# A change to a kernel

A Trainium2 kernel in raw Bass. Each change is traced through the code before it is run; then its result is given, and at the end why.

## The inputs

From the reference program:

~~~python
kernel_name = 'mk_conv_preact_d4_conv_nchw64_r2_3c5e35'
~~~

The reference program's inputs, by name, type and shape:

~~~text
x: float32 [4, 32, 32, 32]
L0_conv_W1: float32 [288, 32]
L0_conv_W2: float32 [2592, 32]
L0_conv_bias_w: float32 [32, 1, 1]
L1_conv_weight: float32 [32, 32, 3, 3]
L1_conv_bias: float32 [32]
L2_conv_W_in: float32 [32, 32]
L2_conv_b_in: float32 [32]
L2_conv_Wq: float32 [4, 32, 32, 3, 3]
L2_conv_Wk: float32 [4, 32, 32, 3, 3]
L2_conv_Wv: float32 [4, 32, 32, 3, 3]
L2_conv_Wproj: float32 [4, 4, 32, 32]
L2_conv_b_gates: float32 [4, 32]
L2_conv_W_out: float32 [32, 32]
L2_conv_b_out: float32 [32]
L3_conv_weights1: float32 [32, 32, 32, 32]
~~~

## The kernel

This version passes the check below. Parts that the changes do not touch are left out, as marked.

~~~python
from contextlib import ExitStack
import numpy as np
import concourse.bass as bass
from concourse import mybir
F32 = mybir.dt.float32
BF16 = mybir.dt.bfloat16
I32 = mybir.dt.int32
F32R = mybir.dt.float32r
ACT = mybir.ActivationFunctionType
ALU = mybir.AluOpType
AX = mybir.AxisListType
P = 128
B, C, H, W = 4, 32, 32, 32
HW = H * W
HALF = HW // 2
WP = W + 2
NP = WP * WP
XPW = NP + 76
EPS = 1e-5
LINEAR = None
MAPS = [LINEAR, (0, 0), (0, 1), (1, 0), (1, 1), (1, -1), (2, 0), (0, 2), (1, 2), (1, -2), (2, 1), (2, -1), (2, 2), (2, -2)]
N_MAPS = len(MAPS)
PLANE = 386
TOP = 18 * WP
CUTS = ((0, TOP), (TOP, NP))
COL_TILES = 4
def tap_pair(d, py, px):
    dy, dx = d or (0, 0)
    qy, qx = py + dy, px + dx
    if not (0 <= qy <= 2 and 0 <= qx <= 2):
        return None
    return py * 3 + px, qy * 3 + qx
PAIRS = [(m, py, px) for m, d in enumerate(MAPS) for py in range(3) for px in range(3) if tap_pair(d, py, px)]
N_KEPT = 45
assert len(PAIRS) == 9 + N_KEPT
ROUNDS = [PAIRS[i:i + COL_TILES] for i in range(0, len(PAIRS), COL_TILES)]
VOLTERRA_SCALE = float(np.float32(1.0 / np.sqrt(N_KEPT)))
HEADS, HC = 4, 8
G = B * HEADS
KH = H - 2
KEYS = KH * KH
KHALF = KEYS // 2
DT = KEYS // P
KREST = KEYS - DT * P
KDIFF = KEYS
KW = KEYS + KHALF
K_RANGES = (slice(0, KHALF), slice(KDIFF, KW), slice(KHALF, KEYS))
PARTS = 2
HALF_TILES = HALF // P
SLOTS = G // 2
ROW_TILE = P // 2
STACK = PARTS * PARTS * HC
M_ROW = STACK + 1
MAX_ROWS = STACK + 1
S_ROWS = M_ROW + PARTS
ROWS_OF_MAX = HEADS * HALF_TILES
EXP_UNITS = HEADS * DT + 1
PRING = 8
GATES = (0, 2, 3)
SCORE_RING = (0, 1, 2)
MAX_RING = (3, 4, 5, 6)
O_RING = (7,)
XIN_BANKS = (0, 1, 2, 6, 3, 4, 5, 7)
PIECES = (slice(0, HALF), slice(HALF, HALF + HALF // 2), slice(HALF + HALF // 2, HW))
GATE_BANKS = ((3, 4, 5), (3, 4, 5), (0, 1, 2))
OUT_BANKS = (4, 7, 6)
MODES = 32
KG = MODES // 4
FIRST_AHEAD = 16
BLOCKS_PER_STEP = 4.5
STEP = 's0 X s1 X s2 X V s3 X'
REST_STEP = 's0 X V'
MOVED = 4
REPLICAS = [(what, j, n, engine) for j in range(2)
            for what, n, engine in (("k", 0, "act"), ("q", 0, "dve"), ("k", 1, "act"), ("k", 2, "dve"))]
ORDER_OF_MAX = [(2 * j + u) * HALF_TILES + qt for j in range(2) for qt in range(HALF_TILES) for u in range(2)]
WINDOW_AT = {(2, 5): "mean", (2, 9): "value", (2, 13): "gate"}
PAIRED = (0, 3, 6)
INTERLEAVE = True
MODE_STAGES = [(k2, lh) for k2 in range(2) for lh in range(2)]
POOL_MODES = 2
WM_PIECES = 4
WM_COLS = KG * MODES * C // WM_PIECES
def attention_plan():
    stream, i = [], 0
    def put(kind, *rest):
        nonlocal i
        stream.append((kind, i, *rest))
        i += 1
    for r in REPLICAS[:4]:
        put("replica", *r)
    group = []
    for s in range(2 * B):
        for p, a in enumerate(ORDER_OF_MAX):
            if s == 0 and p == 4:
                for r in REPLICAS[4:]:
                    put("replica", *r)
            kinds = ("diff", "first") if s < 1 or p % 8 in PAIRED else ("first", "second")
            group.append([("max", s, a, kind) for kind in kinds])
            if p % 2:
                for items in (zip(*group) if INTERLEAVE else group):
                    for item in items:
                        put(*item)
                group = []
            if (s, p) in WINDOW_AT:
                put("window", WINDOW_AT[(s, p)])
        stream.append(("split", s))
        put("turn", s)
    for at in [at for at, item in enumerate(stream) if item[0] == "turn"]:
        n = min(MOVED, len(stream) - 1 - at)
        moved = stream[at + 1:at + 1 + n] + [stream[at]]
        numbers = sorted(item[1] for item in moved)
        stream[at:at + 1 + n] = [(item[0], k, *item[2:]) for item, k in zip(moved, numbers)]
    plan = []
    def take(n):
        while n > 0 and stream:
            item = stream.pop(0)
            plan.append(item)
            if item[0] != "split":
                n -= 1
    early = [("conv", "q", 1, px) for px in range(3)] + [("qsplit",)]
    early += [("conv", "v", e, px) for e in range(2) for px in range(3)] + [("vcopy",), ("vt", 0), ("vt", 1)]
    take(4 + 2)
    for item in early:
        plan.append(item)
        take(2)
    take(len(REPLICAS) + 2 * ROWS_OF_MAX + 1 + FIRST_AHEAD - 6 - 2 * len(early))
    due, prev, later, step = 0.0, None, [], 0
    for s in range(2 * B):
        for t in range(DT + 1):
            pattern = (STEP if t < DT else REST_STEP).split()
            n0 = s * EXP_UNITS + t * HEADS
            due += BLOCKS_PER_STEP * (1.0 if t < DT else 0.6)
            taken = places = 0
            for what in pattern:
                if what[0] == "s":
                    plan.append(("score", n0 + int(what[1])))
                elif what[0] == "V":
                    if prev:
                        plan.append(("values", *prev, what[1:]))
                else:
                    places += 1
                    k = int(due * places / pattern.count("X") + 1e-6)
                    take(k - taken)
                    taken = max(taken, k)
            due -= taken
            if prev and prev[1] == DT:
                later += [(step, ("read", prev[0])), (step + 1, ("write", prev[0]))]
                if prev[0] == 2 * B - 2:
                    later += [(step + 1, ("gates", 0)), (step + 2, ("cell", 0)), (step + 3, ("hidden", 0)),
                              (step + 4, ("out", 0))]
            plan += [item for at, item in later if at <= step]
            later = [(at, item) for at, item in later if at > step]
            prev = (s, t)
            step += 1
    plan += [("values", *prev, "")] + [item for _, item in later]
    plan += [("read", prev[0]), ("write", prev[0])]
    plan += [("gates", 1), ("cell", 1), ("gates", 2), ("hidden", 1), ("cell", 2), ("out", 1), ("hidden", 2),
             ("out", 2)]
    assert not stream
    return plan
CONSTS = {}
def _place(names):
    at = 0
    for name, n in names:
        CONSTS[name] = (at, n)
        at += n
    return at
N_FIRST = _place([("l0w", len(PAIRS) * 32), ("l0bias", 1)])
N_CONST = N_FIRST
for _name, _n in [("l1w", 3 * 32), ("bsel", 32), ("dmask", B), ("l1bias", 1), ("win", P), ("bin", 1), ("qkv", 3 * 3 * 32),
                  ("v2w", 9 * 32), ("proj", 3 * 32), ("proj2", 3 * 32), ("ones", P), ("gbias", 3), ("wout", P),
                  ("bout", 1), ("selk", 2 * PARTS * P), ("selq", 2 * PARTS * P), ("ident", P),
                  ("hmask", 2 * HEADS), ("srows", 1), ("mrows", 1), ("jsum", 32), ("mt", P), ("mrt", P), ("mnt", P), ("mt_back", P),
                  ("mnt_back", P)]:
    CONSTS[_name] = (N_CONST, _n)
    N_CONST += _n
def build(nc, x, consts, wmodes, out):
    ctx = ExitStack()
    with ctx:
        def sb(name, shape, dt=F32):
            return ctx.enter_context(nc.sbuf_tensor(name, shape, dt))
        def sem(name):
            return ctx.enter_context(nc.semaphore(name))
        xa = sb("xa", [P, HW])
        xb = sb("xb", [P, HW])
        xc = sb("xc", [P, HW])
        xp = sb("xp", [P, XPW])
        base_c = nc.sbuf_base
        cst = sb("cst", [P, N_CONST])
        stats = sb("stats", [P, 12])
        small = sb("small", [P, 16])
        base_a = nc.sbuf_base
        arena_a = sb("arena_a", [P, G * HALF + SLOTS * KW])
        base_b = nc.sbuf_base
        arena_b = sb("arena_b", [P, PRING * HALF + B * HW + KG * MODES * C])
        vt = sb("vt", [P, DT, G, 32])
        vrest = sb("vrest", [P, B, P])
        ot = sb("ot", [P, 2, HALF])
        on = sb("on", [P, 2, HALF])
        rden = sb("rden", [P, 2, 16])
        relus = sb("relus", [P, 3, KHALF])
        sums = sb("sums", [P, 2, KHALF], BF16)
        ident_r = sb("ident_r", [P, P], F32R)
        mx = sb("mx", [P, ROWS_OF_MAX, 2])
        negm = sb("negm", [P, ROWS_OF_MAX])
        wsum = sb("wsum", [P, 3, H])
        win9 = sb("win9", [P, 2, 9])
        a2 = sb("a2", [P, 1])
        gb = sb("gb", [P, 3])
        zeros = sb("zeros", [P, 512], BF16)
        def c_(name, r0=0, r1=P):
            at, n = CONSTS[name]
            return cst[r0:r1, at:at + n]
        maps = arena_a[:, 0:N_MAPS * NP].rearrange("p (m n) -> p m n", n=NP)
        def over(base, name, words, shape):
            return nc.alloc_sbuf_tensor_at(name, [P] + shape, F32R, offset=base + 4 * words)[:]
        qst = over(base_a, "qst", 0, [2, SLOTS, HALF])
        kst = over(base_a, "kst", G * HALF, [SLOTS, KW])
        krest = over(base_c, "krest", 0, [SLOTS, P])
        mcols = over(base_c, "mcols", SLOTS * P + 3 * P, [P])
        mt_sb = over(base_c, "mt_sb", SLOTS * P + 4 * P, [P])[0:2 * ROWS_OF_MAX]
        assert SLOTS * P + 5 * P <= CONSTS["l0bias"][0]
        qst_f, kst_f, mt_f = (r.bitcast(F32) for r in (qst, kst, mt_sb))
        TMP = G * HALF
        l1s = cst[0:96, SLOTS * P:SLOTS * P + 3 * P].rearrange("p (s m) -> p s m", s=3)
        xm = arena_a[:, 0:8192].rearrange("p (n m) -> p n m", m=64)
        tmp3 = arena_a[:, TMP:TMP + 6 * HW].rearrange("p (t n) -> p t n", n=HW)
        l0q = arena_b[:, 8192:8192 + B * HW].rearrange("p (b n) -> p b n", b=B)
        l0t = arena_b[:, 8192 + B * HW:8192 + (B + 1) * HW]
        xst = arena_b[:, 0:B * H * WP].rearrange("p (b n) -> p b n", b=B)
        at = B * H * WP
        vs = arena_b[:, at:at + KEYS]
        at += KEYS
        k_first = arena_b[:, at:at + KHALF]
        k_diff = arena_b[:, at + KHALF:at + 2 * KHALF]
        assert at + 2 * KHALF <= 8192 - KW
        kparts = over(base_b, "kparts", 8192, [PARTS, KW + 2])
        qparts = over(base_b, "qparts", 8192 + PARTS * (KW + 2), [PARTS, HW])
        at = 8192 + PARTS * (KW + 2) + PARTS * HW
        planes = arena_b[:, at:at + 3 * PLANE]
        at += 3 * PLANE
        at += -at % 8
        at += -at % 8
        select = over(base_b, "select", at, [2, 2, PARTS, P])
        assert at + 4 * PARTS * P <= 16384
        pattern_f = arena_b[0:1 + PARTS, 8192 - KW:8192]
        kparts_f, qparts_f = kparts.bitcast(F32), qparts.bitcast(F32)
        probs = arena_b[:, 0:PRING * HALF].rearrange("p (s n) -> p s n", n=HALF)
        attn = arena_b[:, PRING * HALF:PRING * HALF + B * HW].rearrange("p (b n) -> p b n", b=B)
        wm = arena_b[:, PRING * HALF + B * HW:]
        y1 = arena_b[:, 0:4 * HW]
        z1 = arena_b[:, 4 * HW:6 * HW]
        ps = ctx.enter_context(nc.psum_tensor("ps", [P, 8, 512], F32))
        def banks(i, n=2):
            return ps[:, i:i + n, :].rearrange("p a n -> p (a n)")
        q_dram = nc.dram_tensor("q_scratch", [PARTS, 2, HC, G, HALF], F32, kind="Internal").ap()
        k_dram = nc.dram_tensor("k_scratch", [PARTS, HC, G, KW], F32, kind="Internal").ap()
        x_loaded = [sem("x_loaded0"), sem("x_loaded1")]
        first_loaded = sem("first_loaded")
        consts_loaded = sem("consts_loaded")
# ... lines 262 to 354 left out
        def interior(ap):
            return ap[:, WP + 1:WP + 1 + 32 * WP].rearrange("p (y x) -> p y x", x=WP)[:, :, 0:W]
        def window(image, py, px, y0, ny, nx):
            rows = image[:, (y0 + py) * WP:(y0 + py + ny) * WP].rearrange("p (y x) -> p y x", x=WP)
            return rows[:, :, px:px + nx]
        plan = attention_plan()
        def block_bank(i):
            return MAX_RING[i % len(MAX_RING)]
# ... lines 363 to 369 left out
        for item in plan:
            if item[0] == "split":
                split_after[item[1]] = vector_reads
            elif item[0] in ("window", "turn") or (item[0] == "max" and item[4] != "diff"):
                vector_reads += 1
                blocks_read[item[1]] = (max_read, vector_reads)
# ... lines 376 to 395 left out
        for item in plan:
            if item[0] == "max" and item[3] == 0:
                first_kind.setdefault(item[2], item[4])
        turn_of = {item[2]: item[1] for item in plan if item[0] == "turn"}
        def piece_bank(bank, p):
            return ps[:, bank, 0:PIECES[p].stop - PIECES[p].start]
        def first_of_pair(i):
            return partner[i]
        def mode_part(engine, k2, lh, g, part):
            rows = slice(32 * g, 32 * g + 32)
            half = slice(lh * MODES, (lh + 1) * MODES)
            dst = xm[rows].rearrange("p (jh k l) (jl m) -> p jh k (l jl) m", jh=2, k=2, jl=2)[
                :, :, k2, half, 8 * g + 4 * part:8 * g + 4 * part + 4]
            v = tmp3[rows, 4, :].rearrange("p (jh k n b) -> p jh k n b", jh=2, k=2, b=B)[:, :, k2, half]
            u = tmp3[rows, 3, :].rearrange("p (jh k n b) -> p jh k n b", jh=2, k=2, b=B)[:, :, k2, half]
            return engine.tensor_tensor(dst, v, u, ALU.subtract if part else ALU.add)
        def xin_bank(n):
            return ps[0:96, XIN_BANKS[n], :].rearrange("p (y x) -> p y x", x=W)
        def xin_slot(n):
            e, b = divmod(n, B)
            return xst[0:96, b, 16 * e * WP:16 * (e + 1) * WP].rearrange("p (y x) -> p y x", x=WP)[:, :, 1:1 + W]
        @block.sync
        def _(sp):
# ... lines 419 to 431 left out
            for u in range(2):
                r0 = ROW_TILE * u + STACK
                sp.dma_start(qst_f.rearrange("p e s n -> p (e s n)")[r0:r0 + 32, 2 * HALF:].rearrange(
                    "p (a n) -> p a n", n=zero_words), zeros[r0:r0 + 32, :].bitcast(F32).unsqueeze(1).to_broadcast(
                        [32, (G - 2) * 2, zero_words])).then_inc(pattern_in, 16)
            def stack_k(i, s0, s1):
                for u in range(2):
                    for v in range(PARTS):
                        r0 = ROW_TILE * u + PARTS * HC * v
                        src = k_dram.rearrange("t c (s u) n -> u (t c) s n", u=2)[u][:, s0:s1]
                        sp.dma_start(kst_f[r0:r0 + PARTS * HC, s0:s1, :], src).then_inc(k_in[i], 16)
            def stack_q(i, e, s0, s1):
                for u in range(2):
                    for v in range(PARTS):
                        src = q_dram[v, e].rearrange("c (s u) n -> u c s n", u=2)[u][:, s0:s1]
                        for t in range(PARTS):
                            r0 = ROW_TILE * u + HC * (PARTS * v + t)
                            sp.dma_start(qst_f[r0:r0 + HC, e, s0:s1, :], src).then_inc(q_in[i], 16)
            sp.wait_ge(k_high, 3)
            sp.dma_start(k_dram[0].rearrange("c g n -> g c n"), kparts_f[:, 0, 0:KW]).then_inc(kd_written, 16)
# ... lines 452 to 470 left out
            for k in range(WM_PIECES):
                cols = slice(k * WM_COLS, (k + 1) * WM_COLS)
                sp.wait_ge(m_in, 2 * 16 * (k + 1))
                sp.dma_start(wm[:, cols], wmodes[:, cols]).then_inc(wm_loaded, 16)
            for e in range(2):
                half = slice(e * HALF, (e + 1) * HALF)
# ... lines 477 to 480 left out
        def _(pool):
# ... lines 482 to 487 left out
            def rsqrt(n):
                pool.wait_ge(var_ready, n + 1)
                nc.gpsimd.tensor_tensor(small[:, 3:4], small[:, 2:3], minus_half[:], ALU.pow).then_inc(rsqrt_done, 1)
                pool.wait_ge(rsqrt_done, n + 1)
# ... lines 492 to 527 left out
            def rest_tiles(b):
                for u in range(2):
                    r = slice(ROW_TILE * u, ROW_TILE * u + S_ROWS)
                    nc.gpsimd.tensor_tensor(
                        krest[r, 2 * b:2 * b + 2, :].rearrange("p s (h k) -> p s h k", h=HEADS)[:, :, :, 0:KREST],
                        kst[r, 2 * b:2 * b + 2, DT * P:KEYS].unsqueeze(2).to_broadcast([S_ROWS, 2, HEADS, KREST]),
                        c_("hmask", r.start, r.stop).rearrange("p (s h) -> p s h", s=2).unsqueeze(3).to_broadcast(
                            [S_ROWS, 2, HEADS, KREST]), ALU.mult).then_inc(rest_ready, 1)
                rests[0] += 2
                pool.wait_ge(rest_ready, rests[0])
# ... lines 538 to 541 left out
            for item in plan:
                if item[0] == "turn":
# ... lines 544 to 551 left out
                    if 1 <= s < B:
                        pool.wait_ge(k_in[min(s, 2) - 1], 4 * 16)
                        rest_tiles(s)
                elif item[0] == "read" and item[1] < 2 * B - 1:
                    n = item[1]
                    pool.wait_ge(o_summed, n + 1)
# ... lines 558 to 574 left out
        def _(act):
            act.wait_ge(padded, 1)
            for n0, n1 in CUTS:
                nc.scalar.activation(maps[:, 0, n0:n1], xp[:, n0:n1], ACT.Copy).then_inc(act_map, 1)
                nc.scalar.activation(maps[:, 1, n0:n1], xp[:, n0:n1], ACT.Square, scale=VOLTERRA_SCALE ** 0.5
                                     ).then_inc(act_map, 1)
            for e in range(2):
# ... lines 582 to 603 left out
            for item in plan:
                if item[0] == "score":
                    n = item[1]
                    act.wait_ge(scored, n + 1)
                    if n >= PRING:
                        old_half, old = divmod(n - PRING, EXP_UNITS)
                        act.wait_ge(pv_done, old_half * (DT + 1) + old // HEADS + 1)
                    nc.scalar.activation(probs[:, n % PRING, :], ps[:, SCORE_RING[n % len(SCORE_RING)], :], ACT.Exp).then_inc(expd, 1)
                elif item[0] == "max" and item[4] == "diff":
                    i = item[1]
                    d = diffs.index(i)
# ... lines 615 to 617 left out
                    nc.scalar.activation(relus[:, d % 3, :], ps[:, block_bank(i), 0:KHALF], ACT.Relu
                                         ).then_inc(max_relu, 1)
                elif item[0] == "replica" and item[5] == "act":
                    _, i, what, j, n, _ = item
                    act.wait_ge(max_scored, i + 1)
# ... lines 623 to 647 left out
        def _(dve):
            chain = [0]
            norms = [0]
            def link(ins):
                chain[0] += 1
                ins.then_inc(dve_step, 1)
                dve.wait_ge(dve_step, chain[0])
            def norm(src, dst):
                link(nc.vector.bn_stats(stats[:, 0:6], src[:, 0:HALF]))
                link(nc.vector.bn_stats(stats[:, 6:12], src[:, HALF:HW]))
                return norm_from_stats(src, dst)
            def norm_from_stats(src, dst):
                link(nc.vector.bn_aggr(small[:, 0:2], stats[:, :].rearrange("p (a b) -> p a b", b=6)))
                mean, var, v, y, t, nh = (small[:, i:i + 1] for i in range(6))
                nc.vector.tensor_scalar(nh, var, EPS, -0.5, ALU.add, ALU.mult).then_inc(dve_step, 1)
                chain[0] += 1
                nc.vector.tensor_scalar(v, var, EPS, None, ALU.add).then_inc(var_ready, 1)
                norms[0] += 1
                dve.wait_ge(rsqrt_done, norms[0])
                dve.wait_ge(dve_step, chain[0])
                link(nc.vector.scalar_tensor_tensor(t, y, nh, y, ALU.mult, ALU.mult))
                link(nc.vector.scalar_tensor_tensor(y, t, 1.5, y, ALU.add, ALU.mult))
                return nc.vector.tensor_scalar(dst, src3(src, dst), mean, y, ALU.subtract, ALU.mult)
            def src3(src, dst):
                return src.rearrange("p (y x) -> p y x", x=W) if len(dst.shape) == 3 else src
# ... lines 673 to 677 left out
            dve.wait_ge(padded, 1)
            for n0, n1 in CUTS:
                for m, (dy, dx) in list(enumerate(MAPS))[2:]:
                    at = dy * WP + dx
                    nc.vector.scalar_tensor_tensor(maps[:, m, n0:n1], xp[:, n0:n1], VOLTERRA_SCALE,
                                                   xp[:, at + n0:at + n1], ALU.mult, ALU.mult).then_inc(map_ready, 1)
            for e in range(2):
                dve.wait_ge(l0_half, e + 1)
# ... lines 686 to 744 left out
            def split_max(s):
                dve.wait_ge(max_read, split_after[s])
                link(nc.vector.tensor_reduce(negm[:], mx[:], AX.X, ALU.max, negate=True))
                if s > 0:
                    dve.wait_ge(max_scored, turn_of[s - 1] + 1)
                else:
                    dve.wait_ge(mcols_zeroed, 1)
                of_m = mcols[:, 0:2 * ROWS_OF_MAX].rearrange("p (u v j t) -> p v j u t", u=2, v=PARTS, j=2)
                high, low = of_m[:, 0], of_m[:, 1]
                whole = negm[:].rearrange("p (j u t) -> p j u t", j=2, u=2)
                link(nc.vector.tensor_copy(high, whole))
                nc.vector.tensor_tensor(low, whole, high, ALU.subtract).then_inc(m_split, 1)
            dve.wait_ge(l1_read, 4)
            for item in plan:
                if item[0] == "max" and item[4] != "diff":
                    _, i, _, a, kind = item
                    dve.wait_ge(max_scored, i + 1)
# ... lines 762 to 773 left out
                elif item[0] == "split":
                    split_max(item[1])
                elif item[0] == "replica" and item[5] == "dve":
                    _, i, what, j, n, _ = item
                    dve.wait_ge(max_scored, i + 1)
# ... lines 779 to 897 left out
                dve.wait_ge(inv_l_done, s + 1)
                nc.vector.transpose(z1[:, s * HW:(s + 1) * HW].rearrange("p (o h l) -> p o h l", h=2, l=16),
                                    ps[:, 2 * s:2 * s + 2, :].rearrange("p h (o k) -> p o h k", o=C)
                                    ).then_inc(z1_ready, 1)
            for e in range(2):
                dve.wait_ge(inv_k_done, e + 1)
                link(nc.vector.transpose(
                    tmp3[:, 0, :].rearrange("p (k l) -> p l k", l=W)[:, e * W // 2:(e + 1) * W // 2],
                    ps[:, 4 + e, :].rearrange("p (o l) -> p l o", o=C)))
            for e in range(2):
                half = slice(e * HALF, (e + 1) * HALF)
                nc.vector.scalar_tensor_tensor(xb[:, half], tmp3[:, 0, half], 0.5 / HW, xc[:, half],
                                               ALU.mult, ALU.add).then_inc(res_ready, 1)
        @block.tensor
        def _(pe):
            mm = nc.tensor.matmul
            def keep_clock(bank, n):
                for _ in range(n):
                    mm(ps[:, bank, :], zeros[:, 0:P], zeros[:], start=True, stop=True)
            pe.wait_ge(zeros_ready, 1)
            pe.wait_ge(x_loaded[0], 16)
            keep_clock(7, 16)
            l0w = c_("l0w").rearrange("p (s o) -> p s o", o=32)
            pe.wait_ge(first_loaded, 16)
            for e in range(2):
                needed = 0
                for i, taps in enumerate(ROUNDS):
                    if i == 0:
                        pe.wait_ge(act_map, 2 * e + 2)
                    newest = max(m for m, _, _ in taps)
                    if newest > max(needed, 1):
                        needed = newest
                        pe.wait_ge(map_ready, e * (N_MAPS - 2) + newest - 1)
                    for b in range(B):
                        r = slice(32 * b, 32 * b + 32)
                        for j, (m, py, px) in enumerate(taps):
                            last = mm(ps[32 * j:32 * j + 32, 2 * b + e, :].rearrange("p (y x) -> p y x", x=W),
                                      l0w[r, COL_TILES * i + j, :], window(maps[r, m, :], py, px, 16 * e, 16, W),
                                      start=(i == 0), stop=(COL_TILES * (i + 1) + j >= len(PAIRS)), skip_group_check=True)
                last.then_inc(l0_half, 1)
            pe.wait_ge(consts_loaded, 16)
            for e in range(2):
                pe.wait_ge(l0_evac_act, 2 * e + 2)
                pe.wait_ge(l0_evac_dve, 2 * e + 2)
                for b in range(B):
                    last = mm(ps[32 * b:32 * b + 32, e, :], c_("jsum"), l0q[:, b, e * HALF:(e + 1) * HALF],
                              start=True, stop=True)
                last.then_inc(l0_summed, 1)
            mm(ps[0:96, 7, 0:96], c_("ones", 0, 96)[:, 0:96], c_("l1w", 0, 96), start=True, stop=True
               ).then_inc(l1s_done, 1)
            keep_clock(6, 3)
            pe.wait_ge(l0_read, 1)
            keep_clock(6, 4)
            pe.wait_ge(l0_read, 2)
            keep_clock(6, 11)
            pe.wait_ge(padded, 2)
            for i in range(3):
                for r in range(3):
                    at = r * WP + i * PLANE
                    last = mm(ps[32 * r:32 * r + 32, 2 + i, 0:PLANE], c_("bsel"), xp[:, at:at + PLANE],
                              start=True, stop=True)
                last.then_inc(planes_done, 1)
            keep_clock(6, 3)
            pe.wait_ge(l1s_ready, 3)
            for e in range(2):
                pe.wait_ge(planes_ready, e + 2)
                for px in range(3):
                    last = mm(ps[:, e, :].rearrange("p (y x) -> p y x", x=W), l1s[:, px, :],
                              window(planes[0:96, :], 0, px, 16 * e, 16, W), start=(px == 0), stop=(px == 2))
                last.then_inc(l1_done, 1)
            keep_clock(6, 2)
            pe.wait_ge(l1_read, 2)
            keep_clock(6, 8)
            pe.wait_ge(padded, 3)
            for n in range(2 * B):
                e, b = divmod(n, B)
                for r in range(3):
                    last = mm(ps[32 * r:32 * r + 32, XIN_BANKS[n], :].rearrange("p (y x) -> p y x", x=W),
                              c_("win")[:, 32 * b:32 * b + 32],
                              window(xp, r, 1, 16 * e, 16, W), start=True, stop=True)
                last.then_inc(xin_done, 1)
            def conv_tap(banks_of, weights, rows, cols, first, signal, e, px):
                ny = rows // 2
                for b in range(B):
                    last = mm(ps[32 * b:32 * b + 32, banks_of[e], 0:ny * cols].rearrange("p (y x) -> p y x", x=cols),
                              weights[:, px, :], window(xst[:, b, :], first, first + px, ny * e, ny, cols),
                              start=(px == 0), stop=(px == 2))
                if px == 2:
                    last.then_inc(signal, 1)
            qkv = c_("qkv").rearrange("p (a s o) -> p a s o", a=3, o=32)
            images = [slice(32 * b, 32 * b + 32) for b in range(B)]
            v2w = c_("v2w").rearrange("p (s o) -> p s o", o=32)
            proj2 = c_("proj2").rearrange("p (s o) -> p s o", o=32)
            for e in range(2):
                pe.wait_ge(xin_ready, e + 1)
                for px in range(3):
                    conv_tap((0, 1), qkv[:, 1], KH, KH, 1, k_done, e, px)
            for px in range(3):
                conv_tap((2, 7), qkv[:, 0], H, W, 0, q_done, 0, px)
            def ring_bank(i):
                if i >= len(MAX_RING):
                    pe.wait_ge(*blocks_read[i - len(MAX_RING)])
                return block_bank(i)
            def replica(i, what, j, n):
                bank = ring_bank(i)
                r = images[0]
                if what == "k":
                    pe.wait_ge(k_low, n + 1)
                    for u in range(PARTS):
                        last = mm(ps[:, bank, 0:KHALF], select[r, 0, j, u], kparts[r, u, K_RANGES[n]],
                                  start=(u == 0), stop=(u == 1))
                else:
                    pe.wait_ge(q_low, n + 1)
                    for v in range(PARTS):
                        last = mm(ps[:, bank, :], select[r, 1, j, v], qparts[r, v, n * HALF:(n + 1) * HALF],
                                  start=(v == 0), stop=(v == 1))
                last.then_inc(max_scored, 1)
            def of_window(i, what):
                bank = ring_bank(i)
                if what == "mean":
                    pe.wait_ge(win_ready, 6)
                    last = mm(ps[:, bank, 0:9], c_("win"), win9[:, 0, :], start=True, stop=True)
                elif what == "value":
                    pe.wait_ge(*blocks_read[windows["mean"]])
                    for r in images:
                        for s in range(9):
                            last = mm(ps[r, bank, 0:1], v2w[r, s, :], win9[r, 1, s:s + 1], start=(s == 0), stop=(s == 8))
                else:
                    pe.wait_ge(*blocks_read[windows["value"]])
                    for r in images:
                        for k in range(3):
                            last = mm(ps[r, bank, k:k + 1], proj2[r, k, :], a2[r, :], start=True, stop=True)
                last.then_inc(max_scored, 1)
            def turn_values(part):
                if part == 0:
                    pe.wait_ge(vs_ready, 1)
                    pe.wait_ge(q_low, 2)
                    for t in range(4):
                        last = nc.tensor.transpose(ps[:, 7, t * P:(t + 1) * P], vs[:, t * P:(t + 1) * P], c_("ident"))
                else:
                    for t in range(4, DT):
                        nc.tensor.transpose(ps[:, 2, (t - 4) * P:(t - 3) * P], vs[:, t * P:(t + 1) * P], c_("ident"))
                    for h in range(HEADS):
                        last = mm(ps[32 * h:32 * h + KREST, 2, 3 * P:4 * P], vs[:, DT * P:KEYS], c_("ident"),
                                  start=True, stop=True)
                last.then_inc(vt_done, 1)
            def max_block(i, s, a, kind):
                bank = ring_bank(i)
                e, b = divmod(s, B)
                h, qt = divmod(a, HALF_TILES)
                j, u = divmod(h, 2)
                r = slice(ROW_TILE * u, ROW_TILE * u + MAX_ROWS)
                at = {"first": 0, "second": KHALF, "diff": KDIFF}[kind]
                mm(ps[:, bank, 0:KHALF], qst[r, e, 2 * b + j, qt * P:(qt + 1) * P], kst[r, 2 * b + j, at:at + KHALF],
                   start=True, stop=True).then_inc(max_scored, 1)
            def turn_maxima(i, s):
                bank = ring_bank(i)
                pe.wait_ge(m_split, s + 1)
                mm(ps[:, bank, 0:P], mcols[:], ident_r[:], start=True, stop=True).then_inc(max_scored, 1)
            def score_tile(n):
                half, i = divmod(n, EXP_UNITS)
                e, b = divmod(half, B)
                bank = SCORE_RING[n % len(SCORE_RING)]
                if n >= len(SCORE_RING):
                    pe.wait_ge(expd, n - len(SCORE_RING) + 1)
                if i == 0:
                    pe.wait_ge(m_in, 2 * 16 * (half + 1))
                if i < HEADS * DT:
                    t, h = divmod(i, HEADS)
                    j, u = divmod(h, 2)
                    r = slice(ROW_TILE * u, ROW_TILE * u + S_ROWS)
                    last = mm(ps[:, bank, :], kst[r, 2 * b + j, t * P:(t + 1) * P], qst[r, e, 2 * b + j, :],
                              start=True, stop=True)
                else:
                    if half < B:
                        pe.wait_ge(rest_ready, 2 * (b + 1))
                    for j in range(2):
                        last = mm(ps[:, bank, :], krest[:, 2 * b + j, :], qst[:, e, 2 * b + j, :],
                                  start=(j == 0), stop=(j == 1))
                last.then_inc(scored, 1)
            def values(half, t, part):
                cols = {"": slice(0, HALF), "0": slice(0, HALF // 2), "1": slice(HALF // 2, HALF)}[part]
                n0 = half * EXP_UNITS + t * HEADS
                bank = O_RING[half % len(O_RING)]
                if t == 0 and half >= len(O_RING):
                    pe.wait_ge(o_read, half - len(O_RING) + 1)
                if t < DT:
                    pe.wait_ge(expd, n0 + HEADS)
                    for h in range(HEADS):
                        last = mm(ps[32 * h:32 * h + 32, bank, cols], vt[:, t, half % B * HEADS + h, :],
                                  probs[:, (n0 + h) % PRING, cols], start=(t == 0), stop=False,
                                  skip_group_check=True)
                else:
                    pe.wait_ge(expd, n0 + 1)
                    last = mm(ps[:, bank, cols], vrest[:, half % B, :], probs[:, n0 % PRING, cols], start=False,
                              stop=True, skip_group_check=True)
                if part != "0":
                    last.then_inc(pv_done, 1)
            proj = c_("proj").rearrange("p (s o) -> p s o", o=32)
            windows = {item[2]: item[1] for item in plan if item[0] == "window"}
            pe.wait_ge(fixed_ready, 2)
            for item in plan:
                if item[0] == "max":
                    _, _, s, a, kind = item
                    if s == 0 and a % (2 * HALF_TILES) == 0 and kind == "diff":
                        for what, n in (("q", 0), ("k", 0), ("k", 1)):
                            pe.wait_ge(*copied[a // (2 * HALF_TILES), what, n])
                    elif s in (1, 2) and a == 0 and kind == first_kind[s]:
                        pe.wait_ge(pattern_in, 4 * 16)
                        pe.wait_ge(k_in[s - 1], 4 * 16)
                        pe.wait_ge(q_in[s - 1], 8 * 16)
                    elif s == B and a == 0 and kind == first_kind[s]:
                        pe.wait_ge(q_in[2], 8 * 16)
                    max_block(*item[1:])
                elif item[0] == "replica":
                    replica(*item[1:5])
                elif item[0] == "window":
                    of_window(*item[1:])
                elif item[0] == "conv":
                    _, what, e, px = item
                    if what == "q":
                        conv_tap((2, 7), qkv[:, 0], H, W, 0, q_done, e, px)
                    else:
                        if (e, px) == (0, 0):
                            pe.wait_ge(k_low, 3)
                        conv_tap((0, 1), qkv[:, 2], KH, KH, 1, v_done, e, px)
                elif item[0] == "vt":
                    turn_values(item[1])
                elif item[0] == "turn":
                    turn_maxima(*item[1:])
                elif item[0] == "score":
                    if item[1] == 0:
                        pe.wait_ge(vt_zeroed, 3 + HEADS)
                        pe.wait_ge(vt_ready, 2 + HEADS)
                        pe.wait_ge(rep_act, replicated[1][0])
                        pe.wait_ge(rep_dve, replicated[1][1])
                    score_tile(item[1])
                elif item[0] == "values":
                    values(*item[1:])
                elif item[0] == "gates":
                    p = item[1]
                    if p == 0:
                        for i in range(len(MAX_RING)):
                            pe.wait_ge(*blocks_read[turn_of[2 * B - 1] - i])
                    elif p == 1:
                        pe.wait_ge(x3_ready, 1)
                        keep_clock(6, 9)
                    else:
                        pe.wait_ge(expd, 2 * B * EXP_UNITS)
                    pe.wait_ge(attn_ready, B if p == 0 else 2 * B)
                    for i in range(3):
                        for b in range(B):
                            last = mm(piece_bank(GATE_BANKS[p][i], p)[32 * b:32 * b + 32], proj[:, i, :],
                                      attn[:, b, PIECES[p]], start=True, stop=True)
                        last.then_inc(gate_done, 1)
                elif item[0] == "out":
                    p = item[1]
                    if p > 0:
                        keep_clock(6, 4)
                    pe.wait_ge(h_ready, p + 1)
                    mm(piece_bank(OUT_BANKS[p], p), c_("wout"), tmp3[:, 5, PIECES[p]], start=True, stop=True
                       ).then_inc(wout_done, 1)
            pe.wait_ge(x3_ready, 3)
            keep_clock(7, 16)
            for i, m in enumerate(("mt", "mrt")):
                for e in range(2):
                    pe.wait_ge(t1_ready, e + 1)
                    last = mm(ps[:, 2 * i + e, :], c_(m), tmp3[:, 0, e * HALF:(e + 1) * HALF], start=True, stop=True)
                last.then_inc(rows_done, 1)
            for i, m in enumerate(("mt", "mrt")):
                pe.wait_ge(t2_ready, i + 1)
                src = tmp3[:, 1 + i, :].rearrange("p (c k) -> p c k", k=MODES)
                for b in range(B):
                    for g in range(4):
                        dst = ps[32 * g:32 * g + 32, 4 + 2 * i + b // 2, (b % 2) * 256:(b % 2 + 1) * 256]
                        last = mm(dst.rearrange("p (c k) -> p c k", k=KG), c_(m)[:, 32 * b:32 * b + 32],
                                  src[:, :, KG * g:KG * (g + 1)], start=True, stop=True)
                    if b % 2:
                        last.then_inc(cols_done, 1)
            keep_clock(3, 11)
            pe.wait_ge(wm_loaded, WM_PIECES * 16)
            xv = xm.rearrange("p (jh k l) m -> p k l jh m", jh=2, k=2)
            wv = wm.rearrange("p (jh k l m) -> p k l jh m", jh=2, k=2, m=2 * C)
            for i, (k2, lh) in enumerate(MODE_STAGES):
                pe.wait_ge(xm_dve, (i + 1) * (8 - POOL_MODES))
                pe.wait_ge(xm_pool, (i + 1) * POOL_MODES)
                for l in range(lh * MODES // 2, (lh + 1) * MODES // 2):
                    for jh in range(2):
                        last = mm(banks(4 * k2, 4)[64 * jh:64 * jh + 64, 64 * l:64 * l + 64], xv[:, k2, l, jh],
                                  wv[:, k2, l, jh], start=True, stop=True)
                if lh == 1:
                    last.then_inc(mix_done, 1)
            yv = y1.rearrange("p (k jl o g s b) -> p s b jl o g k", k=2, jl=2, o=C, g=4, s=2)
            pe.wait_ge(y1_ready, 2)
            keep_clock(0, 5)
            for s, m in enumerate(("mt", "mnt")):
                for jl in range(2):
                    pe.wait_ge(y1_ready, 3 + jl)
                    for jh in range(2):
                        j = 2 * jh + jl
                        zv = ps[:, 2 * s + jh, :].rearrange("p (o g k j) -> p j o g k", g=4, j=2, k=2)
                        for b in range(B):
                            last = mm(zv[32 * b:32 * b + 32, jl], c_(m)[:, 32 * j:32 * j + 32], yv[:, s, b, jl],
                                      start=(jl == 0), stop=True, skip_group_check=True)
                last.then_inc(inv_l_done, 1)
            for s in range(2):
                pe.wait_ge(z1_ready, s + 1)
                zs = z1[:, s * HW:(s + 1) * HW].rearrange("p (o l) -> p o l", l=W)
                for e in range(2):
                    last = mm(ps[:, 4 + e, :].rearrange("p (o l) -> p o l", o=C), c_(("mt_back", "mnt_back")[s]),
                              zs[:, :, e * W // 2:(e + 1) * W // 2], start=(s == 0), stop=(s == 1))
                    if s == 1:
                        last.then_inc(inv_k_done, 1)
def transform_matrix(n):
    if n == 1:
        return np.ones((1, 1), np.float32)
    m = transform_matrix(n // 2)
    k = np.arange(n // 2)
    cas = (np.cos(2 * np.pi * k / n) + np.sin(2 * np.pi * k / n)).astype(np.float32)[:, None]
    even = np.zeros((n // 2, n), np.float32)
    even[:, 0::2] = m
    odd = np.zeros((n // 2, n), np.float32)
    odd[:, 1::2] = m
    return np.concatenate([even + cas * odd, even - cas * odd], axis=0)
def blocks(m):
    out = np.zeros((P, P), np.float32)
    for b in range(B):
        out[32 * b:32 * b + 32, 32 * b:32 * b + 32] = m
    return out
def layout_consts(i):
    c = np.zeros((P, N_CONST), np.float32)
    def put(name, value, rows=P):
        at, n = CONSTS[name]
        c[0:rows, at:at + n] = np.asarray(value).reshape(rows, n)
    w1 = np.asarray(i["L0_conv_W1"]).reshape(C, 9, 32)
    w2 = np.asarray(i["L0_conv_W2"]).reshape(C, 9, 9, 32)
    l0 = np.zeros((C, len(PAIRS), 32), np.float32)
    for s, (m, py, px) in enumerate(PAIRS):
        p, q = tap_pair(MAPS[m], py, px)
        l0[:, s, :] = w1[:, p] if MAPS[m] is LINEAR else w2[:, p, q]
    put("l0w", np.tile(l0, (B, 1, 1)))
    put("l0bias", np.tile(np.asarray(i["L0_conv_bias_w"]).reshape(32), B))
    put("l1w", np.asarray(i["L1_conv_weight"])[:, :, ::-1, ::-1].transpose(2, 1, 3, 0), 96)
    bsel = np.zeros((B, C, 32), np.float32)
    dmask = np.zeros((4, 32, B), np.float32)
    for b in range(B):
        bsel[b, :, b] = 1
        dmask[:, b, b] = 1
    put("bsel", bsel)
    put("dmask", dmask)
    put("ones", blocks(np.ones((32, 32), np.float32)))
    put("l1bias", np.tile(np.asarray(i["L1_conv_bias"]), B))
    put("win", blocks(np.asarray(i["L2_conv_W_in"]).T))
    put("bin", np.tile(np.asarray(i["L2_conv_b_in"]), B))
    qkv = np.stack([np.asarray(i["L2_conv_" + n])[0] for n in ("Wq", "Wk", "Wv")])
    put("qkv", qkv.transpose(3, 2, 0, 4, 1), 96)
    put("v2w", np.tile(np.asarray(i["L2_conv_Wv"])[2].reshape(32, C, 9).transpose(1, 2, 0), (B, 1, 1)))
    wproj = np.asarray(i["L2_conv_Wproj"])[list(GATES)]
    proj = np.zeros((HEADS, 32, 3, 32), np.float32)
    proj[:, 0:HC] = wproj[:, 0].reshape(3, 32, HEADS, HC).transpose(2, 3, 0, 1)
    put("proj", proj)
    put("proj2", np.tile(wproj[:, 2].transpose(2, 0, 1), (B, 1, 1)))
    put("gbias", np.tile(np.asarray(i["L2_conv_b_gates"])[list(GATES)].T, (B, 1)))
    put("wout", blocks(np.asarray(i["L2_conv_W_out"]).T))
    put("bout", np.tile(np.asarray(i["L2_conv_b_out"]), B))
    put("ident", np.eye(P, dtype=np.float32))
    copy_of = np.zeros((2, 2, PARTS, HEADS, HC, 2, ROW_TILE), np.float32)
    for h in range(HEADS):
        j, u = divmod(h, 2)
        for k in range(HC):
            for part in range(PARTS):
                for other in range(PARTS):
                    copy_of[0, j, part, h, k, u, HC * (PARTS * other + part) + k] = 1
                    copy_of[1, j, part, h, k, u, HC * (PARTS * part + other) + k] = 1
    copy_of = copy_of.reshape(2, 2 * PARTS, 32, P).transpose(0, 2, 1, 3)
    put("selk", copy_of[0], 32)
    put("selq", copy_of[1], 32)
    hmask = np.zeros((2, ROW_TILE, 2, HEADS), np.float32)
    srows = np.zeros((2, ROW_TILE), np.float32)
    for u in range(2):
        for j in range(2):
# ... lines 1279 to 1283 left out
    put("jsum", np.tile(np.eye(32, dtype=np.float32), (4, 1)))
# ... lines 1285 to 1293 left out
def kernel(**inputs):
# ... lines 1295 to 1298 left out
    arrays = {"x": np.ascontiguousarray(np.asarray(inputs["x"]).reshape(P, HW)),
              "consts": layout_consts(inputs), "wmodes": np.ascontiguousarray(wmodes)}
    nc = bacc.Bacc("TRN2", target_bir_lowering=False, num_devices=1)
    args = [nc.dram_tensor(n, a.shape, F32, kind="ExternalInput").ap() for n, a in arrays.items()]
    out = nc.dram_tensor("out", [P, HW], F32, kind="ExternalOutput").ap()
# ... lines 1304 to 1307 left out
~~~

## The check

Each version is built for the chip and then run in the instruction-level simulator with its race detector on. The run must end, and the outputs must be finite and agree with the reference within bounds. A version can fail by a data race, a semaphore race, a deadlock, NaN or inf, wrong values, a read of memory that it has not written, or a refusal by the build. The simulator fills memory that was never written with NaN and refuses most reads of bytes that still belong to an earlier tile. The race detector takes semaphore waits and drains, with what follows from them, as order. Queue order serves between TensorE's matmuls and transposes, except in the row-tile case below; on another engine it does not order a compute instruction's write after an earlier compute instruction's read, whatever the distance. It also counts as data races, when nothing orders them, two engines on one PSUM bank and 32-partition quadrant, reads included; two matmuls from different row tiles of one tiling mode into one bank and quadrant; and two Pool instructions in which different Q7 cores both read or both write the same 16 partitions, the cores being counted from each operand's start partition. A wait on an engine's compute instruction covers its earlier compute instructions. Most reads of SBUF or PSUM bytes last written under another tensor's name are refused, padding included.

## Change 1, to the kernel above

~~~diff
--- before.py
+++ after.py
@@ -68,7 +68,7 @@
 KG = MODES // 4
 FIRST_AHEAD = 16
 BLOCKS_PER_STEP = 4.5
-STEP = 's0 X s1 X s2 X V s3 X'
+STEP = 's0 X s1 X s2 X V0 s3 X V1'
 REST_STEP = 's0 X V'
 MOVED = 4
 REPLICAS = [(what, j, n, engine) for j in range(2)
~~~

### Trace

1. Diff, one hunk: `STEP` changes from `'s0 X s1 X s2 X V s3 X'` to `'s0 X s1 X s2 X V0 s3 X V1'`. `REST_STEP` is unchanged. The plan items `("values", s, t, "")` of full steps become two items with parts "0" and "1". Touched: PSUM bank 7 (`O_RING`), columns 0:256 and 256:512, ring slots of `probs`, and the semaphores `pv_done`, `expd`, `o_read`.

2. Does the plan builder parse the new words? `what[0] == "s"` fails for "V0" and "V1". The "V" branch then appends `("values", *prev, what[1:])`, and `cols` has keys "0" and "1". `pattern.count("X")` stays 4, so `take` counts do not move. Step (0,0) has `prev` None and emits nothing.

3. Which groups are split? DT = 900 // 128 = 7. Step t emits values of the previous step. Steps t=0..6 use `STEP`, so groups (s-1,7), (s,0), ..., (s,5) come as halves. Step t=7 uses `REST_STEP`, so (s,6) is whole, and the final `("values", *prev, "")` is whole too.

4. Is `pv_done` still incremented once per group? `if part != "0": last.then_inc(pv_done, 1)` fires for "" and "1" only, 8 per half. The increment on part 1's last matmul also covers part 0, because the Trainium skill's TensorE page says matmuls complete in program order. The ACT overwrite of a `probs` slot behind that wait is therefore ordered after both reads.

5. Can the later increment deadlock? Exp n waits for the group of n-8. In step (0,2), n=8..11 need pv_done 1..1, given by V1 at the end of step (0,1), before score 8. In a middle trip, step (1,1) has n=33..36: tiles 33 to 35 have old 25..27 and need 7. Tile 36 has old 28 and needs 8, issued as V1 of step (1,0). Score 36 on the PE waits `expd` 34, and exp 33 needs only 7. Last half, t=7: n=231 has old 20 in half 7, needing 56+6=62, supplied by V1 of step (7,6). No cycle appears. The later read item is added after the pattern, hence after V1.

6. Does `o_read` hold? Both parts of t=0 wait on `o_read` at half; the wait is merely repeated. No other matmul between V0 and V1 targets bank 7, since s3 uses banks 0..2 and maxima use 3..6.

7. What do the accumulation flags do? The matmul is `mm(ps[32 * h:32 * h + 32, bank, cols], ..., start=(t == 0), stop=False, skip_group_check=True)`. The Trainium skill's page "PSUM — Partial Sum Buffer" says a first matmul of a group clears the written bits over the entire 2 KiB bank on every quadrant it writes, whatever columns it names; the data stays.

8. By hand for half 0, quadrant h=0, bank 7. Step (0,1), V0, t=0: bits of 0:512 cleared, columns 0:256 written with tile 0's product, bits 0:256 set. Then V1, t=0, start=True again: bits of 0:512 cleared, including 0:256; columns 256:512 written and their bits set. Columns 0:256 hold data with clear bits.

9. Step (0,2), V0, t=1, start=False on 0:256: bits clear, so it overwrites tile 0's partial sum and sets the bits. V1, t=1 on 256:512 finds bits set and adds. Trips t=2..6 and the `vrest` matmuls add everywhere. The result in columns 0:256 omits keys 0..127 while columns 256:512 are complete. Quadrants h=1..3 behave alike, and all eight halves repeat it.

10. Could something restore the bits between V1 of t=0 and V0 of t=1? Only TensorE sets them, and nothing else writes bank 7 there. Could a check refuse it? `skip_group_check=True` is given, and the skill says the chip raises no error for this. Are the values non-finite? The sum over remaining keys of exponentials is positive, so the outcome is finite.

11. Is the damage visible? Keys 0..127 of 900 vanish from attention for 256 of every 512 queries, in all images and heads. Even if a denominator row in the same bank loses the same tile, the average is over another key set, and the error passes through `proj`. The evacuation code is left out, as are the numeric bounds.

12. Weighing: build, ordering and slot reuse close at steps 2 to 6; the cleared bits at step 8 occur on every schedule. The forecast is finite but wrong values, by the second `start=True` in one bank and quadrant. The residual doubt is only tolerance.

Verdict before the run: it gives wrong values (chance of passing: 4 in 100).

### Result

The version produced NaN or inf.

~~~text
NonfiniteError: rden has 768 nonfinite elements, 1.171875%
~~~

## Trying a fix

Steps 7 to 9 found it: the second `start=True` makes columns 0:256 lose tile 0. Only step 10's finiteness claim fails. Likely some denominators held almost only keys 0..127, so the rest underflowed to zero and `rden` took infinite reciprocals, 768 elements by the message.

~~~diff
--- before.py
+++ after.py
@@ -1086,5 +1086,5 @@
                     for h in range(HEADS):
                         last = mm(ps[32 * h:32 * h + 32, bank, cols], vt[:, t, half % B * HEADS + h, :],
-                                  probs[:, (n0 + h) % PRING, cols], start=(t == 0), stop=False,
+                                  probs[:, (n0 + h) % PRING, cols], start=(t == 0 and part != "1"), stop=False,
                                   skip_group_check=True)
                 else:
~~~

V0 of t=0 runs first and clears bank 7's bits in all four quadrants. V1 then finds columns 256:512 clear and overwrites the old data, leaving the bits of 0:256 set, so every later tile adds in both halves. No wait, count or space changes, and the group of t=0 is always split. The remaining risk is an ordering fault in left-out lines that the nonfinite stop hid. Chance of passing: 94 in 100.

The patched version passed the check.

The passing run confirms that one opening matmul per quadrant suffices, and that no other fault was hidden behind the nonfinite stop; the version was not run on a chip. It does not show that underflow made the values nonfinite, which rests on left-out lines. "Only step 10's finiteness claim fails" is false: step 12 repeats it as "finite but wrong values", and its "The residual doubt is only tolerance" fails with it. The patch cures the fault, keeps the split and adds no wait.

## Why change 1 failed

The Trainium skill's page "PSUM — Partial Sum Buffer" gives the deciding rule: a first matmul clears the written bits of its whole 2 KiB bank in the quadrants it writes, not the data, and a later matmul without the flag overwrites where the bit is clear. Before the change, one matmul per quadrant covered all 512 columns at t=0. By the same page, a chip would lose the same partial sums without an error.

The trace in hindsight. Steps 7 to 9 found the lost tile correctly. Step 10 went wrong: "The sum over remaining keys of exponentials is positive, so the outcome is finite." That holds for real numbers, not for fp32, where an exponential can underflow to 0.

The printed code gave reason to doubt it. `split_max` takes the negated row maximum and `turn_maxima` transposes its two parts, which likely enter the scores before `ACT.Exp`. Then only the dominant key is assured a term near 1, and dropping the tile that may hold it removes the guard against a zero denominator.

Step 11 even named a denominator row that "loses the same tile" but treated it only as an average over other keys. Step 12 left doubt only about tolerance. The possibility of inf was visible before the run; that these inputs reach it was not. The recount of waits in steps 4 and 5 stands, and the patched version passed with those waits unchanged.

To carry over. When an accumulation group is split by columns within one PSUM bank and quadrant, check that no part issues `start=True` while another part that has already begun still has matmuls to add. Where the parts alternate, as here, give it to the first-issued part alone, provided that the bits of the other columns are not set again before their first matmul. If the lost part can hold the maximum key of a softmax, check the denominator for underflow to zero before forecasting finite values.
